# A change to a kernel

A Trainium2 kernel in raw Bass. Each change is traced through the code before it is run; then its result is given, and at the end why.

## The inputs

From the reference program:

~~~python
kernel_name = 'mk_early_fusion_d1_tok_img256_r4_c5a8d3'
~~~

The reference program's inputs, by name, type and shape:

~~~text
x: float32 [4, 64, 128, 64]
txt: float32 [4, 128, 64]
L0_tok_W: float32 [64, 1152]
L0_attn_W_in: float32 [128, 64]
L0_attn_conv_w: float32 [64, 1, 4]
L0_attn_conv_b: float32 [64]
L0_attn_W_bc: float32 [128, 64]
L0_attn_b_bc: float32 [128]
L0_attn_W_lam: float32 [64, 64]
L0_attn_b_lam: float32 [64]
L0_attn_A: float32 [64, 64]
L0_attn_W_out: float32 [64, 64]
L0_ffn_Wq_pk: float32 [64, 512]
L0_ffn_pk_keys: float32 [2, 64, 8, 32]
L0_ffn_Wq: float32 [64, 512]
L0_ffn_keys_table: float32 [32768, 64]
L0_ffn_values_table: float32 [32768, 64]
L0_ffn_Wo: float32 [512, 64]
~~~

## The kernel

This version passes the check below. Parts that the changes do not touch are left out, as marked.

~~~python
from contextlib import ExitStack
import numpy as np
import concourse.bass as bass
from concourse import mybir
F32 = mybir.dt.float32
BF16 = mybir.dt.bfloat16
U32 = mybir.dt.uint32
U16 = mybir.dt.uint16
ALU = mybir.AluOpType
ACT = mybir.ActivationFunctionType
AX = mybir.AxisListType
P = 128
BATCH, CHANNELS, TIME, VARS = 4, 64, 128, 64
PATCH, STRIDE = 16, 8
PATCHES = TIME // STRIDE
FREQS = PATCH // 2 + 1
DIM = 64
TEXT = 128
TOKENS = VARS * PATCHES
LEN = TOKENS + TEXT
TILES = LEN // P
STATE = 64
TAPS = 4
PAIRS = STATE // 2
CHUNKS = 3
CH = LEN // CHUNKS
UNITS = CHUNKS * PAIRS
LAG = 5
# ... lines 29 to 35 stand in the diff
PLACES = [sum(LIMITS[:a]) for a in range(TOP)]
CANDS = sum(LIMITS)
LOWEST = float(np.finfo(np.float32).min)
MASKED = -1e30
LN_EPS = 1e-5
DECAY_EPS = 1e-6
SCAN_EARLY, SCAN_LATE, SCAN_RATE, SCAN_LEAD = 8, 6, 4, 36
DENSE_LEAD, DENSE_LEAST = 10, 4
RANK_EARLY, RANK_LATE, RANK_RATE, RANK_LEAD = 14, 10, 7, 22
DENSE_FROM = 2
DENSE_HEADS = (6, 7)
ALL_TILES = BATCH * TILES
ALL_CHUNKS = BATCH * CHUNKS
ALL_STEPS = 4 * ALL_TILES
AHEAD = 6
SLOTS = 3
# ... lines 52 to 58 left out
CUT = TOP + 0.5
# ... lines 60 to 64 left out
def dense_tile(g):
    return g // 3 >= DENSE_FROM
def dense_head(g, h):
    return dense_tile(g) and h in DENSE_HEADS
def gather_heads(g):
    return tuple(h for h in range(HEADS) if not dense_head(g, h))
def row_groups(g):
    heads = gather_heads(g)
    return [heads[i:i + GROUP] for i in range(0, len(heads), GROUP)]
def rank_pieces(g):
    halves = [(what, half) for what in (MAX_A, FIND_A, REPLACE_A, MAX_B, FIND_B) for half in range(2)]
    pairs = [(what, 0) for what in (PAIR_VALUES, PAIR_ROWS, BEST_A, BEST_B, SHIFT)]
    rows = [(what, k) for k in range(len(row_groups(g))) for what in (COMPARE, ADD_UP)]
# ... lines 78 to 83 stand in the diff
GROUP_AT = {key: i for i, key in enumerate((g, h[0]) for g in range(ALL_TILES) for h in row_groups(g))}
DENSE_UNITS = [(n, d) for n in range(DENSE_FROM, ALL_CHUNKS) for d in range(len(DENSE_HEADS))]
DENSE_TICKS = len(DENSE_UNITS) * KEY_CHUNKS
DENSE_LAG = 2
CHUNK_TICKS = len(DENSE_HEADS) * KEY_CHUNKS
DENSE = []
for _k in range(0, DENSE_TICKS, CHUNK_TICKS):
    DENSE += [None, *range(_k, _k + CHUNK_TICKS)] + [None] * DENSE_LAG
SCAN = []
for _n in range(ALL_CHUNKS):
    SCAN += [_n * PAIRS + _p for _p in range(PAIRS)]
    if _n == 0 or _n % CHUNKS == CHUNKS - 1:
        SCAN += [None] * LAG
SCAN_AT = {u: j for j, u in enumerate(SCAN) if u is not None}
# ... lines 98 to 105 left out
def make_plan():
    plan = [("tok", 0, 0), ("tok", 0, 1), *[("front", 0, k) for k in range(4)], ("keys",)]
# ... lines 108 to 114 left out
    ranks = [(g, piece) for g in range(1, ALL_TILES) for piece in rank_pieces(g)]
    unprepared = []
    for step in range(ALL_STEPS):
# ... lines 118 to 151 left out
        if t < ALL_TILES and t // 3 < outed and (not ranks or ranks[0] > (simmed, (FIND_B, 1))):
# ... lines 153 to 156 left out
        while ranks and len(pieces) < (RANK_EARLY if early else RANK_LATE if late else RANK_RATE):
# ... lines 158 to 160 left out
            if piece[0] >= COMPARE and step < 4 * (t - AHEAD) + 4:
# ... lines 162 to 194 left out
    plan += [("normal", ALL_STEPS - 1), ("finish", ALL_TILES - 1), ("close", ALL_TILES - 1)]
# ... lines 196 to 198 left out
def wide_keys(name, a):
    if name == "keys":
# ... lines 201 to 212 left out
def wide_steps():
    out = ["weff"]
    for name, *a in PLAN:
        out += wide_keys(name, a)
        if name == "step":
            g, pair = divmod(a[0] - 1, 4)
            heads = (2 * pair, 2 * pair + 1)
            gaps = {0: ("score", g, heads[0]), 2: ("turned", g, heads[0]), 3: ("score", g, heads[1]),
                    5: ("turned", g, heads[1])}
            for i, (_, _, _, chores) in enumerate(a[1]):
                out += [gaps[i]] if a[0] and i in gaps else []
                for what, *c in chores:
                    out += wide_keys(what, c)
    return out
def small_steps():
    out = []
    for name, *a in PLAN:
# ... lines 230 to 236 stand in the diff
    out = []
    for name, *a in PLAN:
        chores = [c for period in a[1] for c in period[3]] if name == "step" else [(name, *a)]
        for what, *c in chores:
            if what == "front" and c[1] == 0:
                out += [("in", c[0])]
            elif what == "out" and c[1] == 1:
                out += [("out", c[0])]
    return {key: i for i, key in enumerate(out)}
NORM_AT = norms()
class Count:
    def __init__(self, filled, drained, steps):
        self.filled, self.drained = filled, drained
        self.at = {key: i for i, key in enumerate(steps)}
    def before(self, key):
        return self.at[key]
    def after(self, key):
        return self.at[key] + 1
def program(nc, x, text, text_t, w_tok, dft, w_in, conv_w, conv_b, w_bc, b_bc, w_lam, b_lam, decay, w_out,
            w_qpk, keys, w_q, tables, dense_tables, w_o, ident_d, fold_d, causal_d, out):
    with ExitStack() as ctx:
# ... lines 258 to 261 left out
        def sem(name):
            return ctx.enter_context(nc.semaphore(name))
        wide = ps("wide", [P, 3, 512])
        small = ps("small", [P, 512])
# ... lines 266 to 271 left out
        ident = sb("ident", [P, P])
# ... lines 273 to 296 left out
        place_of = sb("place_of", [P, CANDS, TOP], U16)
# ... lines 298 to 318 left out
        top_v = sb("top_v", [P, 2 * HEADS, TOP])
        top_i = sb("top_i", [P, 2 * HEADS, TOP], U32)
        idx1 = sb("idx1", [P, HEADS, TOP])
        cand = sb("cand", [P, HEADS, CANDS])
        best = sb("best", [P, HEADS, TOP])
        best_at = sb("best_at", [P, HEADS, TOP], U32)
        hot_f = sb("hot_f", [P, GROUP * CANDS * TOP // 2])
        hot_u = hot_f[:].bitcast(U16)
        hot = hot_u.rearrange("p (h c j) -> p h c j", c=CANDS, j=TOP)
        marks = hot_u[:, 0:2 * TOP * KEYS].rearrange("p (s j k) -> p s j k", s=2, k=KEYS)
        cand_i = hot_f[:, 0:HEADS * CANDS].rearrange("p (h c) -> p h c", c=CANDS)
        best_of = sb("best_of", [P, HEADS, TOP], U16)
        cand_of = sb("cand_of", [P, HEADS * CANDS, 2], U16)
        expo = sb("expo", [P, HEADS, TOP])
        zmax = sb("zmax", [P, HEADS])
        zsum = sb("zsum", [P, HEADS])
        zinv = sb("zinv", [P, AHEAD, HEADS])
        row_i = sb("row_i", [P, AHEAD, HEADS * TOP], U32)
        weight = sb("weight", [P, AHEAD, HEADS, TOP])
        apart = sb("apart", [P, 2, 2, KEYS])
        flags = sb("flags", [P, 2, CANDS])
        taken = sb("taken", [P, 2, TOP])
        depth = sb("depth", [P, 2, 2, TOP, 2], U16)
        top_of = sb("top_of", [P, 2, 2, TOP, 2], U16)
        natural = sb("natural", [P, 2, 4, 2, KEYS], BF16)
        rows = sb("rows", [P, SLOTS, TOP, ROW])
        vals = sb("vals", [P, TILES, HEADS, DIM])
        k_nat = sb("k_nat", [P, 2, DIM])
# ... lines 347 to 361 left out
        t_ring = sb("t_ring", [P, TABLE_SLOTS, TABLE_PART, ROW])
        acc_t = sb("acc_t", [P, 2, 2, CH])
        rows_flat = rows[:].rearrange("p h j r -> p (h j r)")
# ... lines 365 to 367 left out
        x2_late = vals[:].rearrange("p t h d -> p (t h d)")[:, 0:64 * VARS].rearrange("p (t v) -> p t v", v=VARS)
# ... lines 369 to 380 left out
        small_use = Count(sem("small_filled"), sem("small_drained"), small_steps())
# ... lines 382 to 400 left out
        carried = sem("carried")
        cy_ready = sem("cy_ready")
        y_summed = sem("y_summed")
        gated = sem("gated")
        h1_copied = sem("h1_copied")
        rank_step = sem("rank_step")
        sims_used = sem("sims_used")
        shifted = sem("shifted")
        expo_ready = sem("expo_ready")
        row_i_ready = sem("row_i_ready")
        weight_ready = sem("weight_ready")
        natural_ready = sem("natural_ready")
# ... lines 413 to 419 stand in the diff
        stored = sem("stored")
        table_in = [sem(f"table_in{i}") for i in range(TABLE_SLOTS)]
        s_ready = sem("s_ready")
        e_ready = sem("e_ready")
        m_ready = sem("m_ready")
        r_ready = sem("r_ready")
        summed = sem("summed")
        acc_copied = sem("acc_copied")
        loads = [
            (ident[:], ident_d), (fold[:], fold_d), (causal[:], causal_d), (wqpk_s, w_qpk), (keys_s, keys),
            (win[:, 0, :], w_in[:, 0:DIM]), (win[:, 1, :], w_in[:, DIM:]), (win[:, 2, :], w_in[:, DIM:]),
            (cw[0:DIM, :], conv_w), (cw[DIM:P, :], conv_w), (cb[0:DIM, :], conv_b), (cb[DIM:P, :], conv_b),
# ... lines 432 to 438 left out
        def plain(eng):
            eng.sem_inc(passed, 1)
# ... lines 441 to 443 left out
        def tile_of(g):
            return slice(g % TILES * P, (g % TILES + 1) * P)
        def pair_at(step):
            return divmod(step, 4)
        def slot(g, h):
            return GATHER_AT[g, h] % SLOTS
        def landed(eng, g, h):
            eng.wait_ge(gathered[slot(g, h)], 16 * TOP * (GATHER_AT[g, h] // SLOTS + 1))
        block = ctx.enter_context(nc.Block())
        @block.sync
        def _(sync):
# ... lines 455 to 458 left out
            def load_half(b, half):
                lo = 64 * half
                place = x_place(b, half)
                if half and b:
                    sync.wait_ge(wide_use.filled, wide_use.after(("tok", b, 0)))
# ... lines 464 to 478 left out
            def store(g):
                b, t = divmod(g, TILES)
                sync.wait_ge(wide_use.drained, wide_use.after(("fin", g)))
                sync.dma_start(out[b, t * P:(t + 1) * P, :], out_s[:]).then_inc(stored, 16)
            def keep_rows(n):
                sync.wait_ge(wide_use.drained, wide_use.after(("in", n, "gates")))
# ... lines 485 to 489 left out
            def spread_rows(ring, landed, which, pair):
                n, p = divmod(2 * pair, PAIRS)
                source = bc_d[n % 2, 2 * which:2 * which + 2].rearrange("l r p f -> (l r) (p f)")
                sync.dma_start(ring[:, pair % 2, :, :], source[:, p * CH:(p + 2) * CH].unsqueeze(1)
                               .broadcast_to([2 * COPIES, DIM // COPIES, 2 * CH])).then_inc(landed[pair % 2], 16)
            kept, b_next, c_next, part_next = [0], [0], [0], [0]
            pairs = ALL_CHUNKS * PAIRS // 2
            def scan_tick(j):
                while b_next[0] < pairs and SCAN_AT[2 * b_next[0]] <= j + 2 and 2 * b_next[0] // PAIRS < kept[0]:
                    pair = b_next[0]
                    sync.wait_ge(bc_stored, 4 * 16 * (2 * pair // PAIRS + 1))
                    ring_free(sync, bu_ready, 2 * pair - 2)
                    spread_rows(b_ring, b_in, 0, pair)
                    b_next[0] += 1
                while c_next[0] < pairs and SCAN_AT[2 * c_next[0]] + 1 <= j:
                    pair = c_next[0]
                    ring_free(sync, cy_ready, 2 * pair - 2)
                    spread_rows(c_ring, c_in, 1, pair)
                    c_next[0] += 1
            def dense_tick(x):
                k = dense_at(x, 0)
                while (k is not None and part_next[0] * TABLE_PART < DENSE_TICKS
# ... lines 512 to 515 left out
                    sync.dma_start(t_ring[:, part % TABLE_SLOTS, :, :],
                                   dense_tables[DENSE_UNITS[unit][1], :, q * TABLE_PART:(q + 1) * TABLE_PART, :]
# ... lines 518 to 542 left out
            for e in PLAN:
                entry(*e)
            sync.wait_ge(stored, 16 * ALL_TILES)
        @block.gpsimd
        def _(pool):
            nc.gpsimd.iota(head_base[:], [[KEYS * KEYS, HEADS]], base=0,
                           channel_multiplier=0).then_inc(pos_ready, 1)
            nc.gpsimd.iota(place, [[1, KEYS]], base=0, channel_multiplier=0).then_inc(pos_ready, 1)
            pool.wait_ge(wide_use.filled, wide_use.after("wcomb"))
            pool.wait_ge(set_up, SETUP_STEPS)
            for g in range(ALL_TILES):
                for heads in row_groups(g):
                    for h in heads:
# ... lines 556 to 562 stand in the diff
                            nc.gpsimd.indirect_dma_start(
                                rows[:, i % SLOTS, j, :], None, tables,
                                bass.IndirectOffsetOnAxis(ap=row_i[:, g % AHEAD, at:at + 1], axis=0),
                            ).then_inc(gathered[i % SLOTS], 16)
        @block.scalar
        def _(act):
            nc.scalar.preload_act_table_set(EXP_AND_LN)
            act.wait_ge(weights_in, 16 * len(loads))
            act.wait_ge(set_up, 2)
            nc.scalar.activation(sp[1], sp[0], ACT.Exp).then_inc(spread, 1)
            act.wait_ge(wide_use.filled, wide_use.after("weff"))
            nc.scalar.copy(w_eff[:].rearrange("p k o -> p (k o)"), wide_flat[:, 0:512]).then_inc(wide_use.drained, 1)
            act.wait_ge(set_up, SETUP_STEPS)
            def full(key):
                act.wait_ge(wide_use.filled, wide_use.after(key))
            def full_small(key):
                act.wait_ge(small_use.filled, small_use.after(key))
            def keys_copy():
                full("wcomb")
                nc.scalar.copy(wcomb[:], wide_flat[0:DIM, 0:1024]).then_inc(wide_use.drained, 1)
# ... lines 583 to 588 left out
            def tok(b, half):
# ... lines 590 to 594 left out
                nc.scalar.copy(dst, src).then_inc(wide_use.drained, 1)
            def front(n, part):
                if part == 1:
                    inverse_root("in", n)
                elif part == 2:
                    full(("in", n, "proj"))
                    nc.scalar.copy(upad[:, TAPS - 1:][:, cols_of(n)], wide[:, 1, 0:CH]).then_inc(u_copied, 1)
                    ring_free(act, gated, n - CHUNKS + 1)
                    nc.scalar.activation(gate[:, cols_of(n)], wide[DIM:P, 0, 0:CH], ACT.Gelu
                                         ).then_inc(wide_use.drained, 1)
                    nc.scalar.preload_act_table_set(EXP_AND_LN)
                elif part == 3:
# ... lines 607 to 610 left out
                    nc.scalar.activation(bc_f[:], wide[:, 0, 0:CH], ACT.Identity, bias=bbc[:]
                                         ).then_inc(wide_use.drained, 1)
# ... lines 613 to 629 left out
            def acc_copy(x):
                k = dense_at(x, DENSE_LAG)
                if k is not None and k % KEY_CHUNKS == KEY_CHUNKS - 1:
                    n, d = DENSE_UNITS[k // KEY_CHUNKS]
                    act.wait_ge(summed, k + 1)
                    if n >= DENSE_FROM + 2:
                        act.wait_ge(small_use.filled,
                                    small_use.after(("kv", 3 * (n - 2) + 2, DENSE_HEADS[d])))
                    nc.scalar.copy(acc_t[:, n % 2, d, :], acc[:, 0:CH]).then_inc(acc_copied, 1)
# ... lines 639 to 651 left out
            def out_of_scan(n, part):
                if part == 2:
# ... lines 654 to 657 left out
                    nc.scalar.copy(h1_t[:, cols_of(n)], h_t[:, cols_of(n)]).then_inc(h1_copied, 1)
            def query(g):
                full(("q", g))
                nc.scalar.mul(q_t[:].rearrange("p a t -> p (a t)"), wide_flat[:, 0:512], DIM ** -0.5)
                if g > 2:
                    act.wait_ge(wide_use.drained, wide_use.after(("fin", g - 3)))
                nc.scalar.copy(res[:, g % 3, :], wide[:, 1, 0:DIM]).then_inc(wide_use.drained, 1)
            def sim(g):
                full(("sim", g))
                ring_free(act, sims_used, g)
                nc.scalar.copy(sims[:].rearrange("p g k -> p (g k)"), wide_flat[:, 0:1024]
                               ).then_inc(wide_use.drained, 1)
            def prepare(g):
# ... lines 671 to 675 left out
                nc.scalar.copy(turned_parts[:, n % 2, :, :, lo:lo + P].rearrange("p d a t -> p (d a) t"),
                               wide_flat[:, 0:8 * P].rearrange("p (a t) -> p a t", t=P)
                               ).then_inc(wide_use.drained, 1)
            def exponentials(g):
                act.wait_ge(shifted, g + 1)
                ring_free(act, weight_ready, g)
                nc.scalar.activation(expo[:], best[:], ACT.Exp).then_inc(expo_ready, 1)
            def exponential_row(g, h):
                n = (g % TILES + 1) * P
                act.wait_ge(max_ready, HEADS * g + h + 1)
                nc.scalar.activation(prob[:, 0:n], wide_flat[:, 0:n], ACT.Exp, bias=nmax[:, h:h + 1],
                                     accum_out=rsum[:, h:h + 1]).then_inc(wide_use.drained, 1)
            def turned_copy(g, h):
                full(("turned", g, h))
                n = (g % TILES + 1) * P
                nc.scalar.copy(prob_t[:, 0:n], wide_flat[:, 0:n]).then_inc(wide_use.drained, 1)
            def weigh(g, h, weighted):
                act.wait_ge(weight_ready, g + 1)
                landed(act, g, h)
                at = slot(g, h)
                for j in range(TOP):
                    last = nc.scalar.mul(rows[:, at, j, :], rows[:, at, j, :], weight[:, g % AHEAD, h, j:j + 1])
# ... lines 698 to 711 stand in the diff
                attending, summing = at > 0, g < ALL_TILES
                old, new = (2 * pair, 2 * pair + 1), (2 * s, 2 * s + 1)
                def gap(i):
                    if attending:
                        if i in (1, 4):
                            exponential_row(tt, old[i // 4])
                        elif i in (2, 5):
                            turned_copy(tt, old[i // 5])
# ... lines 720 to 730 stand in the diff
                            nc.scalar.copy(k_t[:, s, tile_of(g)], small[:, 0:P]).then_inc(small_use.drained, 1)
                for i, (ticks, dense, pieces, chores) in enumerate(periods):
                    for _, x in dense[:1]:
                        acc_copy(x)
                    gap(i)
                    for _, x in dense[:1]:
                        dense_tick(x)
                    for _, x in dense[1:]:
                        acc_copy(x)
                        dense_tick(x)
                    for what, j in ticks:
                        if what == "s":
                            scan_tick(j)
# ... lines 744 to 748 left out
            def finish(g):
                full(("turn", g))
                nc.scalar.copy(o_t[:].rearrange("p c t -> p (c t)"), wide_flat[:, 0:512]).then_inc(wide_use.drained, 1)
            def entry(name, *a):
                if name == "keys":
# ... lines 754 to 779 left out
        def _(dve):
# ... lines 781 to 794 left out
            setting(nc.vector.tensor_scalar(sp[2], sp[1], 2.0, None, ALU.add))
# ... lines 796 to 799 left out
            for k in SERIES[1:]:
                setting(nc.vector.scalar_tensor_tensor(sp[3], sp[3], 1.0 / k, sp[2], ALU.add, ALU.mult))
            setting(nc.vector.scalar_tensor_tensor(sp[3], sp[3], 1.0, sp[1], ALU.add, ALU.mult))
            setting(nc.vector.tensor_scalar(sp[0], raw_a, 0.0, None, ALU.max))
            setting(nc.vector.scalar_tensor_tensor(sp[3], sp[3], 2.0, sp[0], ALU.mult, ALU.add))
# ... lines 805 to 808 left out
            setting(nc.vector.tensor_copy(place_of[:], place[:, 0:CANDS].unsqueeze(2).broadcast_to([P, CANDS, TOP])))
            setting(nc.vector.tensor_copy(key_of[:], place))
            for d in range(2):
                setting(nc.vector.tensor_scalar(depth[:, d, 1, :, :],
                                                place[:, 0:TOP].unsqueeze(2).broadcast_to([P, TOP, 2]),
                                                -1.0, float(TOP), ALU.mult, ALU.add))
            setting(nc.vector.tensor_copy(ident_b[:], ident[:]))
            grid = [KEYS, KEYS, KEYS]
            flat = select[:].rearrange("p c (l i) -> p (c l) i", i=KEYS)
            setting(nc.vector.tensor_copy(flat[0:KEYS, :, :], ident[0:KEYS, 0:KEYS].unsqueeze(1).broadcast_to(grid)))
            setting(nc.vector.tensor_copy(flat[KEYS:P, :, :], ident[KEYS:P, KEYS:P].unsqueeze(2).broadcast_to(grid)))
            assert count[0] == SETUP_STEPS, count
            def full(key):
                dve.wait_ge(wide_use.filled, wide_use.after(key))
            def centre(where, n):
# ... lines 824 to 826 left out
                nc.vector.tensor_tensor(xc, h_t[:, cols_of(n)], wide[0:DIM, 0, 0:CH], ALU.subtract
                                        ).then_inc(wide_use.drained, 1)
                dve.wait_ge(wide_use.drained, wide_use.after((where, n, "mean")))
                nc.vector.tensor_tensor(sq, xc, xc, ALU.mult).then_inc(squared, 1)
            def scale(where, n, dst):
# ... lines 832 to 836 left out
                nc.vector.scalar_tensor_tensor(rr, wide[0:DIM, 0, 0:CH], LN_EPS, rr, ALU.add, ALU.mult
                                               ).then_inc(wide_use.drained, 1)
                dve.wait_ge(wide_use.drained, wide_use.after((where, n, "var")))
                nc.vector.tensor_scalar(rr, rr, -0.5, 1.5, ALU.mult, ALU.add).then_inc(newton, 1)
# ... lines 841 to 844 left out
            def front(n, part):
# ... lines 846 to 850 left out
                elif part == 2:
                    dve.wait_ge(u_copied, n + 1)
                    lo = n % CHUNKS * CH
                    nc.vector.tensor_scalar(u, upad[:, lo:lo + CH], cw[:, 0:1], cb[:, 0:1],
                                            ALU.mult, ALU.add).then_inc(convolved, 1)
                    for k in range(1, TAPS):
                        dve.wait_ge(convolved, TAPS * n + k)
                        nc.vector.scalar_tensor_tensor(u, upad[:, lo + k:lo + k + CH], cw[:, k:k + 1],
                                                       u, ALU.mult, ALU.add).then_inc(convolved, 1)
                else:
                    s = sig[:, n % 2, :]
                    dve.wait_ge(sig_exp, n + 1)
                    nc.vector.tensor_scalar(s, s, 1.0, None, ALU.add).then_inc(sig_step, 1)
# ... lines 864 to 866 left out
                    plain(dve)
            def scan_tick(j):
# ... lines 869 to 890 left out
                if u is not None:
# ... lines 892 to 899 left out
                    nc.vector.tensor_tensor_scan(hs_r[u % 2], lam_r[u % 3], v_r[u % 3], start,
                                                 ALU.mult, ALU.add).then_inc(scanned, 1)
# ... lines 902 to 910 left out
            def out_of_scan(n, part):
                cols = cols_of(n)
                if part == 0:
                    full(("out", n, "y"))
                    nc.vector.tensor_tensor(h_t[:, cols], h_t[:, cols], wide[0:DIM, 0, 0:CH], ALU.add
                                            ).then_inc(wide_use.drained, 1)
# ... lines 917 to 923 left out
            def after(ins):
                ranked[0] += 1
                ins.then_inc(rank_step, 1)
                dve.wait_ge(rank_step, ranked[0])
                plain(dve)
            groups = range(2 * HEADS)
            last_two = slice(DENSE_HEADS[0], DENSE_HEADS[-1] + 1)
            def half_of(k):
                return groups[HEADS * k:HEADS * (k + 1)]
            def max_a(g, k):
                if k == 0:
                    dve.wait_ge(wide_use.drained, wide_use.after(("sim", g)))
                    plain(dve)
# ... lines 937 to 939 left out
            def find_a(g, k):
                if dense_tile(g) and k == 0:
                    by_side = [P, 2, len(DENSE_HEADS), KEYS]
# ... lines 943 to 957 left out
            def find_b(g, k):
                for q in half_of(k):
                    last = nc.vector.max_index(top_i[:, q, 8:16], top_v[:, q, 8:16], sims[:, q, :])
                if k:
                    last.then_inc(sims_used, 1)
                    dve.wait_ge(sims_used, g + 1)
                    plain(dve)
            def pairs(dst, first, second):
                for a in range(5):
                    m, o = LIMITS[a], PLACES[a]
                    nc.vector.tensor_tensor(dst[:, :, o:o + m], second[:, :, 0:m],
                                            first[:, :, a:a + 1].broadcast_to([P, HEADS, m]), ALU.add)
                o = PLACES[5]
                nc.vector.tensor_tensor(
                    dst[:, :, o:o + 6].rearrange("p h (a c) -> p h a c", c=2),
                    second[:, :, 0:2].unsqueeze(2).broadcast_to([P, HEADS, 3, 2]),
                    first[:, :, 5:8].unsqueeze(3).broadcast_to([P, HEADS, 3, 2]), ALU.add)
                return nc.vector.tensor_tensor(dst[:, :, PLACES[8]:], first[:, :, 8:],
                                               second[:, :, 0:1].broadcast_to([P, HEADS, 8]), ALU.add)
            def pair_values(g, k):
                after(nc.vector.scalar_tensor_tensor(
                    idx1[:], top_i[:, HEADS:, :], float(KEYS),
                    head_base[:].unsqueeze(2).broadcast_to([P, HEADS, TOP]), ALU.mult, ALU.add))
# ... lines 981 to 998 left out
            def shift(g, k):
                for h in gather_heads(g):
                    last = nc.vector.max_index(best_at[:, h, 8:16], best[:, h, 8:16], cand[:, h, :])
                if dense_tile(g):
                    for h in DENSE_HEADS:
                        last = nc.vector.match_replace(cand[:, h, :], best[:, h, 8:16], cand[:, h, :], LOWEST)
                after(last)
                nc.vector.tensor_copy(best_of[:], best_at[:])
                ring_free(dve, weight_ready, g)
                after(nc.vector.tensor_copy(zmax[:], best[:, :, 0]))
                nc.vector.tensor_tensor(best[:], best[:], zmax[:].unsqueeze(2).broadcast_to([P, HEADS, TOP]),
                                        ALU.subtract).then_inc(shifted, 1)
            def compare(g, k):
                heads = row_groups(g)[k]
# ... lines 1013 to 1019 stand in the diff
                by_two = hot_u[:, 0:m * CANDS * TOP].rearrange("p (c j e) -> p c j e", j=TOP // 2, e=2)
                after(nc.vector.tensor_tensor(
                    by_two, by_two, cand_of[:, lo * CANDS:(lo + m) * CANDS, :].unsqueeze(2)
                    .broadcast_to([P, m * CANDS, TOP // 2, 2]), ALU.mult))
            def add_up(g, k):
                heads = row_groups(g)[k]
                m, lo = len(heads), heads[0]
                table = hot[:, 0:m, :, :]
                for n, far in ((25, 25), (12, 12), (6, 6), (3, 3), (1, 1), (1, 2)):
                    after(nc.vector.tensor_tensor(table[:, :, 0:n, :], table[:, :, 0:n, :],
                                                  table[:, :, far:far + n, :], ALU.add))
                numbers = row_i[:, g % AHEAD, :].rearrange("p (h j) -> p h j", j=TOP)[:, lo:lo + m, :]
                nc.vector.tensor_tensor(numbers, table[:, :, 0, :], table[:, :, 24, :], ALU.add
                                        ).then_inc(row_i_ready, 1)
                dve.wait_ge(row_i_ready, GROUP_AT[g, lo] + 1)
                plain(dve)
            def counts(g, k):
                d = len(DENSE_HEADS)
                after(nc.vector.tensor_scalar(flags[:], cand[:, last_two, :], LOWEST, None, ALU.is_equal))
                for a in range(5):
                    m, o = LIMITS[a], PLACES[a]
                    nc.vector.tensor_reduce(taken[:, :, a:a + 1], flags[:, :, o:o + m], AX.X, ALU.add)
                two = flags[:, :, PLACES[5]:PLACES[8]].rearrange("p d (a c) -> p d a c", c=2)
                nc.vector.tensor_tensor(taken[:, :, 5:8], two[:, :, :, 0], two[:, :, :, 1], ALU.add)
                after(nc.vector.tensor_copy(taken[:, :, 8:], flags[:, :, PLACES[8]:]))
                nc.vector.tensor_copy(depth[:, :, 0, :, :], taken[:].unsqueeze(3).broadcast_to([P, d, TOP, 2]))
                for i in range(d):
                    last = nc.vector.tensor_copy(
                        top_of[:, i, :, :, :],
                        top_i[:].rearrange("p (s h) j -> p s h j", s=2)[:, :, DENSE_HEADS[i], :].unsqueeze(3)
                        .broadcast_to([P, 2, TOP, 2]))
# ... lines 1051 to 1060 left out
            def mark(g, d):
                flat = marks[:].rearrange("p s j (k e) -> p (s j) k e", e=2)
                grid = [P, 2 * TOP, KEYS // 2, 2]
# ... lines 1064 to 1069 left out
            def rank_sums(g, d):
                for n in (8, 4, 2):
                    after(nc.vector.tensor_tensor(marks[:, :, 0:n, :], marks[:, :, 0:n, :], marks[:, :, n:2 * n, :],
                                                  ALU.add))
                last = nc.vector.tensor_tensor(natural[:, d, 3, :, :], marks[:, :, 0, :], marks[:, :, 1, :], ALU.add)
                if d:
                    last.then_inc(natural_ready, 1)
                    dve.wait_ge(natural_ready, g - 3 * DENSE_FROM + 1)
                    plain(dve)
                else:
                    after(last)
            def softmax(g, k):
                dve.wait_ge(expo_ready, g + 1)
                after(nc.vector.tensor_reduce(zsum[:], expo[:], AX.X, ALU.add))
                after(nc.vector.reciprocal(zinv[:, g % AHEAD, :], zsum[:]))
                nc.vector.tensor_tensor(weight[:, g % AHEAD, :, :], expo[:],
                                        zinv[:, g % AHEAD, :].unsqueeze(2).broadcast_to([P, HEADS, TOP]), ALU.mult
                                        ).then_inc(weight_ready, 1)
            RANK_PIECES = (max_a, find_a, replace_a, max_b, find_b, pair_values, pair_rows, best_a, best_b, shift, compare,
                           add_up, counts, parts, mark, rank_sums, softmax)
# ... lines 1090 to 1103 stand in the diff
                                        negate=True).then_inc(max_ready, 1)
            def normal(at):
                g, pair = pair_at(at)
                two = slice(2 * pair, 2 * pair + 2)
                dve.wait_ge(small_use.filled, small_use.after(("o", g, pair)))
                if pair == 0 and g:
                    full(("turn", g - 1))
                nc.vector.reciprocal(rinv[:, two], rsum[:, two]).then_inc(o_inv, 1)
                dve.wait_ge(o_inv, at + 1)
                nc.vector.tensor_tensor(o_n[:, two, :], small[:, P:2 * P].rearrange("p (h d) -> p h d", d=DIM),
                                        rinv[:, two].unsqueeze(2).broadcast_to([P, 2, DIM]), ALU.mult
                                        ).then_inc(small_use.drained, 1)
            def step(at, periods):
                g, s = pair_at(at)
                tt, pair = pair_at(at - 1)
                attending, summing = at > 0, g < ALL_TILES
                old, new = (2 * pair, 2 * pair + 1), (2 * s, 2 * s + 1)
# ... lines 1121 to 1136 stand in the diff
                full(("fin", g))
                ring_free(dve, stored, 16 * g)
                nc.vector.tensor_tensor(out_s[:], res[:, g % 3, :], wide[:, 0, 0:DIM], ALU.add
                                        ).then_inc(wide_use.drained, 1)
            def entry(name, *a):
                if name == "front":
                    front(*a)
                elif name == "ticks":
                    scan_ticks(a[0])
                elif name == "out":
                    out_of_scan(*a)
                elif name == "rank":
                    rank([(a[0], piece) for piece in a[1]])
# ... lines 1150 to 1158 left out
        def _(pe):
            pe.wait_ge(fourier_in, 16 * 2)
            for o in range(DIM):
                for late in range(2):
                    dst = wide_flat[CHANNELS * late:CHANNELS * late + CHANNELS, 0:512]
                    mm = nc.tensor.matmul(dst.rearrange("p (k o) -> p k o", o=DIM)[:, :, o], w18[:, o, :],
                                          dft_s[:, STRIDE * late:STRIDE * late + STRIDE], start=True, stop=True)
            mm.then_inc(wide_use.filled, 1)
            pe.wait_ge(weights_in, 16 * len(loads))
            pe.wait_ge(set_up, SETUP_STEPS)
            def free_wide(key):
                pe.wait_ge(wide_use.drained, wide_use.before(key))
                plain(pe)
            def free_small(key):
                if small_use.before(key):
                    pe.wait_ge(small_use.drained, small_use.before(key))
                plain(pe)
            def fold_keys():
                free_wide("wcomb")
                for q in range(2 * HEADS):
                    mm = nc.tensor.matmul(wide_flat[0:DIM, q * KEYS:(q + 1) * KEYS], wqpk_s[:, q, :],
                                          keys_s[:, q, :], start=True, stop=True)
                mm.then_inc(wide_use.filled, 1)
            def project(bank, parts, lhs, rhs):
                return nc.tensor.matmul(wide[parts, bank, 0:CH], lhs, rhs, start=True, stop=True)
            def mean_of(where, n):
                free_wide((where, n, "mean"))
                project(0, slice(0, DIM), mean_w, h_t[:, cols_of(n)]).then_inc(wide_use.filled, 1)
            def variance_of(where, n):
                pe.wait_ge(squared, NORM_AT[where, n] + 1)
                free_wide((where, n, "var"))
                project(0, slice(0, DIM), mean_w, sq).then_inc(wide_use.filled, 1)
            def tok(b, half):
                pe.wait_ge(x_in[half], (32 + 16 * half) * (b + 1))
                free_wide(("tok", b, half))
                for k in range(STRIDE):
                    mm = nc.tensor.matmul(wide[0:DIM, 0, :], w_eff[:, k, :], x_place(b, half)[:, k:64:STRIDE, :],
                                          start=(k == 0), stop=(k == STRIDE - 1))
                mm.then_inc(wide_use.filled, 1)
            def front(n, part):
# ... lines 1199 to 1205 left out
                elif part == 2:
# ... lines 1207 to 1209 left out
                    project(1, slice(0, P), win[:, 1:3, :], x_c[:, cols]).then_inc(wide_use.filled, 1)
                else:
# ... lines 1212 to 1214 left out
                    project(1, slice(0, P), wlam[:], u_t[0:DIM, n % 2, :]).then_inc(wide_use.filled, 1)
# ... lines 1216 to 1224 left out
            def spread_scores(x):
                done = dense_at(x, 1)
                if done is not None:
# ... lines 1228 to 1231 left out
                    if c == 0:
                        ring_free(pe, acc_copied, unit)
                    pe.wait_ge(e_ready, done + 1)
                    plain(pe)
# ... lines 1236 to 1239 left out
                if k is not None:
                    unit, c = divmod(k, KEY_CHUNKS)
                    n, d = DENSE_UNITS[unit]
                    ring_free(pe, e_ready, k)
                    plain(pe)
# ... lines 1245 to 1250 left out
            def spread_ranks(x):
                k = dense_at(x, -1)
                if k is not None:
                    unit, c = divmod(k, KEY_CHUNKS)
                    n, d = DENSE_UNITS[unit]
                    if c == 0 and d == 0:
                        pe.wait_ge(wide_use.drained, wide_use.after(("prepare", 3 * n + 2)))
# ... lines 1258 to 1260 left out
            def out_of_scan(n, part):
                if part == 0:
                    pe.wait_ge(gated, n + 1)
                    free_wide(("out", n, "y"))
                    project(0, slice(0, DIM), wout, gy).then_inc(wide_use.filled, 1)
# ... lines 1266 to 1269 left out
            def query(g):
# ... lines 1271 to 1277 left out
                nc.tensor.transpose(wide[:, 1, 0:DIM], h1_t[:, tile_of(g)], ident[DIM:P, DIM:P]
                                    ).then_inc(wide_use.filled, 1)
            def sim(g):
                pe.wait_ge(normed, NORM_AT["out", g // 3] + 1)
                free_wide(("sim", g))
                for n in range(2):
                    mm = nc.tensor.matmul(wide[:, n, :], xn_t[:, tile_of(g)],
                                          wcomb[:, n * 512:(n + 1) * 512], start=True, stop=True)
                mm.then_inc(wide_use.filled, 1)
            def prepare(g):
                pe.wait_ge(natural_ready, (g - 3 * DENSE_FROM) + 1)
                free_wide(("prepare", g))
                for i in range(8):
                    mm = nc.tensor.matmul(wide_flat[:, i * P:(i + 1) * P],
                                          natural[:, i // 4, i % 4, :, :].rearrange("p s k -> p (s k)"), ident_b[:],
                                          start=True, stop=True)
                mm.then_inc(wide_use.filled, 1)
            def scores(g, h):
                hp, half = h // 2, DIM * (h % 2)
                free_wide(("score", g, h))
                n = (g % TILES + 1) * P
                for lo in range(0, n, 512):
                    hi = min(lo + 512, n)
                    mm = nc.tensor.matmul(wide_flat[:, lo:hi], q_t[half:half + DIM, hp, :],
                                          k_t[half:half + DIM, hp, lo:hi], start=True, stop=(hi < n))
                nc.tensor.matmul(wide_flat[:, n - P:n], ident[:], causal[:], start=False, stop=True
                                 ).then_inc(wide_use.filled, 1)
            def turned(g, h):
                free_wide(("turned", g, h))
                for j in range(g % TILES + 1):
                    mm = nc.tensor.transpose(wide_flat[:, j * P:(j + 1) * P], prob[:, j * P:(j + 1) * P], ident[:])
                mm.then_inc(wide_use.filled, 1)
            def attend(g, h):
                pe.wait_ge(wide_use.drained, wide_use.after(("turned", g, h)))
                t = g % TILES
                for j in range(t + 1):
                    mm = nc.tensor.matmul(small[:, P + h % 2 * DIM:P + (h % 2 + 1) * DIM],
                                          prob_t[:, j * P:(j + 1) * P],
# ... lines 1316 to 1334 stand in the diff
                attending, summing = at > 0, g < ALL_TILES
                old, new = (2 * pair, 2 * pair + 1), (2 * s, 2 * s + 1)
                def gap(i):
                    if attending:
                        if i == 0:
                            pe.wait_ge(small_use.drained, small_use.after(("keys", tt, pair)))
                            scores(tt, old[0])
                        elif i == 2:
                            turned(tt, old[0])
# ... lines 1344 to 1353 stand in the diff
                        elif i == 8:
# ... lines 1355 to 1365 stand in the diff
                for i, (ticks, dense, pieces, chores) in enumerate(periods):
                    for what, j in ticks:
                        if what == "s":
                            scan_tick(j)
                    for _, x in dense[:1]:
                        spread_scores(x)
                    gap(i)
                    for _, x in dense[:1]:
                        spread_ranks(x)
                    for _, x in dense[1:]:
                        spread_scores(x)
                        spread_ranks(x)
                    for c in chores:
                        entry(*c)
            def finish(g):
                pe.wait_ge(small_use.drained, small_use.after(("o", g, 3)))
                free_wide(("turn", g))
                for c in range(HEADS // 2):
                    mm = nc.tensor.transpose(wide_flat[:, c * P:(c + 1) * P],
                                             o_n[:].rearrange("p h d -> p (h d)")[:, c * P:(c + 1) * P], ident[:])
                mm.then_inc(wide_use.filled, 1)
            def close(g):
                free_wide(("fin", g))
                for c in range(HEADS // 2):
                    mm = nc.tensor.matmul(wide_flat[:, 0:DIM], o_t[:, c, :], wo[:, c, :], start=(c == 0),
                                          stop=(c == HEADS // 2 - 1))
                mm.then_inc(wide_use.filled, 1)
            def entry(name, *a):
                if name == "keys":
# ... lines 1395 to 1425 left out
def kernel(**inputs):
# ... lines 1427 to 1432 left out
    arrays = {
# ... lines 1434 to 1448 left out
        "keys": a["L0_ffn_pk_keys"].transpose(3, 0, 2, 1).reshape(KEYDIM, 2 * HEADS, KEYS),
        "w_q": a["L0_ffn_Wq"],
        "tables": tables,
        "dense_tables": tables.reshape(HEADS, KEY_CHUNKS, P, ROW)[list(DENSE_HEADS)].transpose(0, 2, 1, 3),
# ... lines 1453 to 1465 left out
~~~

## The check

Each version is built for the chip and then run in the instruction-level simulator with its race detector on. The run must end, and the outputs must be finite and agree with the reference within bounds. A version can fail by a data race, a semaphore race, a deadlock, NaN or inf, wrong values, a read of memory that it has not written, or a refusal by the build. The simulator fills memory that was never written with NaN and refuses most reads of bytes that still belong to an earlier tile.

## Change 1, to the kernel above

~~~diff
--- before.py
+++ after.py
@@ -29,7 +29,7 @@
 HEADS = 8
 KEYS = 64
 TOP = 16
-FOLDED = TOP // 2
+FOLDS = (8, 4, 2)
 KEYDIM = 32
 ROW = 2 * DIM
 LIMITS = [TOP // (a + 1) for a in range(TOP)]
@@ -78,6 +78,8 @@
     dense = [(COUNTS, 0), (PARTS, 0)] + [(what, d) for d in range(2) for what in (MARK, RANKS)]
     return halves + pairs + rows + (dense if dense_tile(g) else []) + [(SOFTMAX, 0)]
 GATHERS = [(g, h) for g in range(ALL_TILES) for h in gather_heads(g)]
+KEYS_OF = [(g, s) for g in range(ALL_TILES) for s in range(HEADS // 2)]
+KEYS_AT = {key: i for i, key in enumerate(KEYS_OF)}
 GATHER_AT = {key: i for i, key in enumerate(GATHERS)}
 EVEN_AT = {key: i for i, key in enumerate(key for key in GATHERS if key[1] % 2 == 0)}
 ODD_AT = {key: i for i, key in enumerate(key for key in GATHERS if key[1] % 2)}
@@ -230,7 +232,8 @@
         if name == "step":
             g, s = divmod(a[0], 4)
             summing = g < ALL_TILES
-            out += [("kv", g, 2 * s), ("kv", g, 2 * s + 1), ("keys", g, s)] if summing else []
+            if summing:
+                out += [("kv", g, h) for h in (2 * s, 2 * s + 1) if dense_head(g, h)] + [("keys", g, s)]
             out += [("o", *divmod(a[0] - 1, 4))] if a[0] else []
     return out
 def norms():
@@ -413,7 +416,8 @@
         gathered = [sem(f"gathered{i}") for i in range(SLOTS)]
         weighted_even = sem("weighted_even")
         weighted_odd = sem("weighted_odd")
-        halved = sem("halved")
+        folding = sem("folding")
+        folded = sem("folded")
         max_ready = sem("max_ready")
         o_inv = sem("o_inv")
         o_normed = sem("o_normed")
@@ -556,7 +560,7 @@
                         i = GATHER_AT[g, h]
                         pool.wait_ge(row_i_ready, GROUP_AT[g, heads[0]] + 1)
                         if i >= SLOTS:
-                            pool.wait_ge(small_use.filled, small_use.after(("kv", *GATHERS[i - SLOTS])))
+                            pool.wait_ge(folded, i - SLOTS + 1)
                         plain(pool)
                         for j in range(TOP):
                             at = h * TOP + j
@@ -698,14 +702,10 @@
                 last.then_inc(weighted, 1)
             def row_copy(g, h):
                 full_small(("kv", g, h))
-                if dense_head(g, h):
-                    act.wait_ge(weight_ready, g + 1)
-                    z = zinv[:, g % AHEAD, h:h + 1]
-                    nc.scalar.mul(vals[:, g % TILES, h, :], small[:, DIM:ROW], z)
-                    nc.scalar.mul(k_nat[:, h % 2, :], small[:, 0:DIM], z).then_inc(small_use.drained, 1)
-                else:
-                    nc.scalar.copy(vals[:, g % TILES, h, :], small[:, DIM:ROW])
-                    nc.scalar.copy(k_nat[:, h % 2, :], small[:, 0:DIM]).then_inc(small_use.drained, 1)
+                act.wait_ge(weight_ready, g + 1)
+                z = zinv[:, g % AHEAD, h:h + 1]
+                nc.scalar.mul(vals[:, g % TILES, h, :], small[:, DIM:ROW], z)
+                nc.scalar.mul(k_nat[:, h % 2, :], small[:, 0:DIM], z).then_inc(small_use.drained, 1)
             def step(at, periods):
                 g, s = pair_at(at)
                 tt, pair = pair_at(at - 1)
@@ -720,11 +720,11 @@
                     if summing:
                         if i == 0 and not dense_head(g, new[0]):
                             weigh(g, new[0], weighted_even)
-                        elif i == 3:
+                        elif i == 3 and dense_head(g, new[0]):
                             row_copy(g, new[0])
                         if i == 3 and not dense_head(g, new[1]):
                             weigh(g, new[1], weighted_odd)
-                        elif i == 6:
+                        elif i == 6 and dense_head(g, new[1]):
                             row_copy(g, new[1])
                         elif i == 7:
                             full_small(("keys", g, s))
@@ -1013,7 +1013,7 @@
                 m, lo = len(heads), heads[0]
                 shape = [P, m, CANDS, TOP]
                 if k == 0 and g >= AHEAD:
-                    dve.wait_ge(small_use.drained, small_use.after(("kv", g - AHEAD, HEADS - 1)))
+                    dve.wait_ge(small_use.filled, small_use.after(("keys", g - AHEAD, HEADS // 2 - 1)))
                 after(nc.vector.tensor_tensor(
                     hot[:, 0:m, :, :], best_of[:, lo:lo + m, :].unsqueeze(2).broadcast_to(shape),
                     place_of[:].unsqueeze(1).broadcast_to(shape), ALU.is_equal))
@@ -1090,14 +1090,28 @@
             def rank(pieces):
                 for g, (what, k) in pieces:
                     RANK_PIECES[what](g, k)
-            def halve(g, h):
-                at = slot(g, h)
-                if h % 2:
+            def fold_rows(g, h, n):
+                at, i = slot(g, h), GATHER_AT[g, h]
+                if n < FOLDS[0]:
+                    dve.wait_ge(folding, len(FOLDS) * i + FOLDS.index(n))
+                elif h % 2:
                     dve.wait_ge(weighted_odd, ODD_AT[g, h] + 1)
                 else:
                     dve.wait_ge(weighted_even, EVEN_AT[g, h] + 1)
-                nc.vector.tensor_tensor(rows[:, at, 0:FOLDED, :], rows[:, at, 0:FOLDED, :],
-                                        rows[:, at, FOLDED:TOP, :], ALU.add).then_inc(halved, 1)
+                plain(dve)
+                nc.vector.tensor_tensor(rows[:, at, 0:n, :], rows[:, at, 0:n, :], rows[:, at, n:2 * n, :], ALU.add
+                                        ).then_inc(folding, 1)
+            def last_rows(g, h):
+                at, i = slot(g, h), GATHER_AT[g, h]
+                if KEYS_AT[g, h // 2]:
+                    dve.wait_ge(small_use.filled, small_use.after(("keys", *KEYS_OF[KEYS_AT[g, h // 2] - 1])))
+                if g >= TILES:
+                    dve.wait_ge(small_use.filled, small_use.after(("o", g // TILES * TILES - 1, h // 2)))
+                dve.wait_ge(folding, len(FOLDS) * (i + 1))
+                plain(dve)
+                nc.vector.tensor_tensor(k_nat[:, h % 2, :], rows[:, at, 0, 0:DIM], rows[:, at, 1, 0:DIM], ALU.add)
+                nc.vector.tensor_tensor(vals[:, g % TILES, h, :], rows[:, at, 0, DIM:], rows[:, at, 1, DIM:], ALU.add
+                                        ).then_inc(folded, 1)
             def row_max(g, h):
                 full(("score", g, h))
                 nc.vector.tensor_reduce(nmax[:, h:h + 1], wide_flat[:, 0:(g % TILES + 1) * P], AX.X, ALU.max,
@@ -1121,16 +1135,20 @@
                 def gap(i):
                     if i == 0 and at > 1:
                         normal(at - 2)
-                    elif i == 1 and summing and not dense_head(g, new[0]):
-                        halve(g, new[0])
-                    elif i == 4 and summing and not dense_head(g, new[1]):
-                        halve(g, new[1])
+                    elif i in (1, 2, 3) and summing and not dense_head(g, new[0]):
+                        fold_rows(g, new[0], FOLDS[i - 1])
+                    elif i in (4, 5, 6) and summing and not dense_head(g, new[1]):
+                        fold_rows(g, new[1], FOLDS[i - 4])
+                def gap_end(i):
+                    if attending and i in (0, 3):
+                        row_max(tt, old[i // 3])
+                    if summing and i in (3, 6) and not dense_head(g, new[i // 6]):
+                        last_rows(g, new[i // 6])
                 for i, (ticks, _, pieces, chores) in enumerate(periods):
                     scan_ticks(ticks)
                     gap(i)
                     rank(pieces)
-                    if attending and i in (0, 3):
-                        row_max(tt, old[i // 3])
+                    gap_end(i)
                     for c in chores:
                         entry(*c)
             def close(g):
@@ -1316,19 +1334,11 @@
                                           vals[:, j, h, :], start=(j == 0), stop=(j == t))
                 return mm
             def row_sum(g, h):
-                if dense_head(g, h):
-                    n, d = g // 3, h - DENSE_HEADS[0]
-                    pe.wait_ge(acc_copied, DENSE_UNITS.index((n, d)) + 1)
-                    free_small(("kv", g, h))
-                    nc.tensor.transpose(small[:, 0:ROW], acc_t[:, n % 2, d, g % 3 * P:(g % 3 + 1) * P], ident[:]
-                                        ).then_inc(small_use.filled, 1)
-                    return
-                pe.wait_ge(halved, GATHER_AT[g, h] + 1)
+                n, d = g // 3, h - DENSE_HEADS[0]
+                pe.wait_ge(acc_copied, DENSE_UNITS.index((n, d)) + 1)
                 free_small(("kv", g, h))
-                for j in range(FOLDED):
-                    mm = nc.tensor.matmul(small[:, 0:ROW], ident[:], rows[:, slot(g, h), j, :], start=(j == 0),
-                                          stop=(j == FOLDED - 1))
-                mm.then_inc(small_use.filled, 1)
+                nc.tensor.transpose(small[:, 0:ROW], acc_t[:, n % 2, d, g % 3 * P:(g % 3 + 1) * P], ident[:]
+                                    ).then_inc(small_use.filled, 1)
             def step(at, periods):
                 g, s = pair_at(at)
                 tt, pair = pair_at(at - 1)
@@ -1344,10 +1354,8 @@
                         elif i == 3:
                             scores(tt, old[1])
                         elif i == 4:
-                            if summing:
-                                pe.wait_ge(small_use.drained, small_use.after(("kv", g, new[0])))
-                            else:
-                                free_small(("o", tt, pair))
+                            free_small(("kv", g, new[0]) if summing and dense_head(g, new[0]) else
+                                       ("keys", g, s) if summing else ("o", tt, pair))
                             attend(tt, old[0])
                         elif i == 5:
                             turned(tt, old[1])
@@ -1355,11 +1363,13 @@
                             free_small(("o", tt, pair))
                             attend(tt, old[1]).then_inc(small_use.filled, 1)
                     if summing:
-                        if i == 2:
+                        if i == 2 and dense_head(g, new[0]):
                             row_sum(g, new[0])
-                        elif i == 6:
+                        elif i == 6 and dense_head(g, new[1]):
                             row_sum(g, new[1])
                         elif i == 7:
+                            if not dense_head(g, new[1]):
+                                pe.wait_ge(folded, GATHER_AT[g, new[1]] + 1)
                             free_small(("keys", g, s))
                             nc.tensor.transpose(small[:, 0:P], k_nat[:].rearrange("p h d -> p (h d)"), ident[:]
                                                 ).then_inc(small_use.filled, 1)
~~~

### Trace

1. The hunks in order.
 - Constants: `FOLDED` (8) becomes `FOLDS = (8, 4, 2)`. `KEYS_OF` and `KEYS_AT` are new, with 36*4 = 144 entries.
 - `small_steps`: a `kv` entry now exists only for dense heads (6 and 7 of g >= 6). `keys` and `o` stay.
 - Semaphores: `halved` goes; `folding` and `folded` come.
 - Pool: reuse of a `rows` slot waits for `folded` instead of a `kv` fill.
 - ACT: `row_copy` handles dense heads only.
 - DVE `compare`: waits for the `keys` fill of g-6 instead of the drain of `kv(g-6, 7)`.
 - DVE: `halve` becomes `fold_rows` (n = 8, 4, 2) and `last_rows`, which writes `k_nat` and `vals`. These run in gaps 1-6 and at the ends of periods 3 and 6.
 - PE `row_sum`: dense heads only.
 - PE gap 4: a wait for the drain *after* `kv(new[0])` becomes `free_small` of `kv`, `keys` or `o`.
 - PE gaps 2, 6 and 7: `row_sum` is conditional, and where `new[1]` is not a dense head a `folded` wait precedes the transpose of `k_nat`.

2. `folding` counts. Gather i=0: n=8 waits `weighted_even`, n=4 waits `folding >= 0+1`, n=2 waits 2, and `last_rows` waits 3*(0+1) = 3. Gather i=1 runs in gaps 4-6 and waits 4, 5, then 6. Gather i=100 uses 301, 302, 303. Each increment comes from DVE in program order, and every fold waits for the fold before it. The counts agree. n=8 adds rows 8..15 onto 0..7, n=4 adds 4..7 onto 0..3, n=2 adds 2..3 onto 0..1, and the last adds row 1 to row 0: all sixteen rows are summed.

3. `rows` slot reuse. Gather i=3 waits `folded >= 1`, posted by the `vals` write of gather 0 after the `k_nat` write on the same queue. Both read slot 0, and DVE is a strict FIFO engine. `folded` counts in the order of `GATHERS`: heads 0..7 for g < 6, 0..5 after. Slot reuse closes at `pool.wait_ge(folded, i - SLOTS + 1)`.

4. `k_nat`. Can `last_rows` overwrite it while PE transposes the previous pair? It waits for `filled` after the previous `keys` entry. For (g+1, head 0) this is `keys(g, 3)`, whose transpose itself follows `free_small(("keys", g, 3))`, hence the ACT drain of `kv(g, 7)`. For dense head 6, ACT waits for `kv(g, 6)` filled, issued by PE after `keys(g, 2)`. PE matmuls complete in program order. At gap 7, where `new[1]` is not a dense head, PE waits for `folded` of `new[1]`, a later index than `new[0]`, so both halves of `k_nat` are written. Closed.

5. `vals`. `last_rows(9, h)` waits for `o(8, h//2)`, the last tile of batch 0, filled in step 33 + h//2, before step 36 + h//2. PE's `attend` of the same tile comes a step after the `folded` wait at gap 7. The alias `x2_late` in `vals` is read by `tok`; the first `last_rows` descends from a gather, from `rank`, from `sim(0)`, which PE issues after the first `tok` reads. Later users of that alias depend on left-out lines.

6. `compare` and the rings of six. g=6 waits for `keys(0, 3)`. Its transpose needs `folded` of heads 0..7, so those gathers have landed and `row_i` and `weight` have been read. g=12 waits for `keys(6, 3)`: its fill follows the drains of `kv(6, 6)` and `kv(6, 7)`, so the ACT reads of `zinv` are over. The plan guards these pieces until step 4*(g-6)+4, while `keys(g-6, 3)` belongs to step 4*(g-6)+3. No cycle appears.

7. `small_use` semaphore. Step 27 (g=6, s=3) has `kv(6,6)`, `kv(6,7)`, `keys(6,3)`, `o(6,2)`; step 26 has `keys(6,2)`, `o(6,1)`. Fills come at gaps 2, 6, 7 and 8 in that order. `free_small` before each fill requires all earlier drains, so the ACT and DVE increments of `drained` cannot swap. The increments stay ordered.

8. The bank of `small`. `small` is `[P, 512]` fp32, exactly one 2 KiB bank, on all quadrants. The Trainium skill's PSUM page says a TensorE write and a ScalarE read of one bank and quadrant collide even at disjoint columns. Which gap 4 wait protects `attend(tt, old[0])`, which writes `small[:, 128:192]`?
 Non-dense: `free_small(("keys", g, s))` waits for every earlier drain, including `o(at-2)` by `normal`. No `kv` read exists. Exclusive.
 Dense, step 27: let `kv(6,6)` have index K. At gap 2 `row_sum` waits `drained >= K`, transposes into `small[:, 0:128]`, and fills K+1. At gap 3 ACT's `row_copy(6, 6)` waits `filled >= K+1`, reads `small[:, DIM:ROW]`, then `small[:, 0:DIM]`, and only then increments `drained` to K+1.
 At gap 4 PE runs `free_small(("kv", g, new[0]))`. `before(key)` returns K, so the wait is `drained >= K`, already met at gap 2. The removed line used `small_use.after(("kv", g, new[0]))`, K+1. The new wait does not cover the ACT read.

9. Does another edge order them? `attend(tt, old[0])` waits for the wide drain after `turned(tt, old[0])`, which ACT posts at gap 2, before `row_copy`. `scores(tt, old[1])` at PE gap 3 calls `free_wide(("score", ...))`, also met by that gap 2 drain. The drain of that score is posted by `exponential_row` at ACT gap 4, after `row_copy`, but PE does not wait for it before `turned` at gap 5. The printed attention path therefore has no edge from the read to the write.

10. Could dense ticks or chores supply one? A `spread_scores` in period 4 waits for `e_ready` of the previous tick; if that tick was in period 3, ACT ran it after gap 3, which orders the pair. A wide chore on PE in period 3 would also wait for ACT's gap 4 drain. But kv(33, 7) needs the last of the 20 `DENSE_UNITS`, so no dense work remains for steps 139 (g=34) and 143 (g=35), which are dense steps too. Across the run, 20 units of KEY_CHUNKS ticks need not fill every period either. Where chores fall is in left-out lines of `make_plan`; a wide chore in period 3 of every one of the 30 dense steps would be needed wherever ticks are absent.

11. Gap 6 on a dense step: `free_small(("kv", g, new[1]))` waits for K+1, so `row_sum` of head 7 is safe. Gap 7 waits for K+2 and gap 8 for K+3. Only gap 4 is exposed. The new operands are `[P, n, 128]` and `[P, 64]` fp32 in SBUF, legal for DVE, with every row written by gathers first. No buffer grows.

12. Weighing: the sums, slots, `k_nat`, `vals` and the counters hold. The one fault found is the gap 4 wait on dense steps, off by one drain: ACT reads the `small` bank while PE may write it. It stands unless hidden chores order every dense step. The forecast is a PSUM bank conflict, reported as a data race, first possible at step 27.

Verdict before the run: it fails with a data race (chance of passing: 25 in 100).

### Result

The version failed with a data race.

~~~text
PsumBankConflict: PSUM bank conflict (core 0): Activation READ(small) and the earlier PE WRITE(small) both use PSUM bank 3, partitions 0-31, and nothing orders them: the earlier instruction is PE instruction #1483 and engine Activation is only synchronized with PE instructions through #1472.
Prior Instruction I-51479 :  PE Matmult out=[dt.float32@small_set+128:[[512, 128], [1, 64]]] in=[dt.float32@vals_set+3328:[[4608, 128], [1, 64]], dt.float32@prob_t_set+768:[[1152, 128], [1, 128]]] start_tensor_calc=False stop_tensor_calc=True tile_size=(128, 128) tile_position=(0, 0) 
Current Instruction I-16405 : ACT Activation wait:S[weight_ready]>=7 out=[dt.float32@vals_set+3456:[[4608, 128], [1, 64]]] in=[dt.float32@small_set+64:[[512, 128], [1, 64]], 0, dt.float32@zinv_set+6:[[48, 128], [1, 1]], 0] func=ActivationFunctionType.Identity 
~~~

## Trying a fix

Step 8 found this. `small_set+128` with `vals_set+3328` (tile 6, head 4) is `attend(6, 4)`, PE gap 4 of step 27; `small_set+64` into `vals_set+3456` is ACT's `row_copy(6, 6)`. The repair must make gap 4 wait for drain K+1, which is `before(("kv", g, new[1]))`.

~~~diff
--- before.py
+++ after.py
@@ -1355,5 +1355,5 @@
                             scores(tt, old[1])
                         elif i == 4:
-                            free_small(("kv", g, new[0]) if summing and dense_head(g, new[0]) else
+                            free_small(("kv", g, new[1]) if summing and dense_head(g, new[1]) else
                                        ("keys", g, s) if summing else ("o", tt, pair))
                             attend(tt, old[0])
~~~

Heads 6 and 7 share a pair and their `kv` entries are adjacent, so gap 4 now waits for K+1, posted after both ACT reads. ACT posts it at gap 3, where `row_copy` itself waits only for the gap 2 fill and `weight_ready`, and the code before the change waited at gap 4 for the same drain, so likely no cycle forms. Gap 6 asks for the same count. Non-dense steps keep their wait. The remaining risk is a second fault hidden behind step 27, such as an alias of `vals` in left-out lines. Chance of passing: 84 in 100.

The patched version passed the check.

The run confirms that waiting for drain K+1 at PE gap 4 removes the conflict and that no further fault stops the simulated check; the patched version was not run on a chip. The patch cures the fault with no more order than the bank needs. It gives up the overlap of `attend(tt, old[0])` with `row_copy` on dense steps. The printed lines show no other place to mend.

## Why change 1 failed

The rule comes from the Trainium skill's PSUM page: a TensorE write and a ScalarE read of one bank and quadrant must be ordered, even at disjoint columns.

Before the change, `small_use.after(("kv", g, new[0]))` made PE wait until ACT had finished both reads.

By the same page a chip would be harmed wherever the accesses overlap in time: `PSUM_COLLISION`, and wrong data for the colliding reader (not run).

The trace in hindsight. Step 8 decided it, and step 9 holds: no printed attention edge replaces the lost one. Recomputed: 144 `KEYS_OF` entries, the `folding` waits 1, 2, 3 and 4, 5, 6, 20 dense units, 30 dense steps, and steps 139 and 143.

The failing run settles the doubt of step 10 for step 27, the first dense step: no hidden chore or dense tick orders the pair there. Step 5 left later users of the `x2_late` alias to left-out lines; the patched version differs from the failing one only at gap 4, and its run reported no fault there.

To carry over. When a wait on `after(key)` is rewritten as a helper that waits on `before(key)`, recount the value: it loses the drain of that entry itself. Test it against every other engine's access to the same PSUM bank and quadrant, disjoint columns included.
